# Learned-similarity top-k attention followed by a routed mixture of experts

A Trainium2 kernel in raw Bass, and a series of changes to it. Each change is traced through the code, then its result is given.

The kernel is written as one instruction stream per engine, ordered against each other by semaphores; many of its SBUF buffers are views into one `arena` tensor whose columns are reused from phase to phase. A first phase runs over 16 batches: VectorE and GpSimd form two layernorms, TensorE transposes and projects through PSUM, and ScalarE and VectorE copy the results out to SBUF. A second phase takes 32 steps per batch, in which ScalarE and VectorE share the `r1` rows, TensorE runs `layer2` and `layer3`, and VectorE picks the 25 best keys and does the attention, but for ScalarE's exponential, on rows that GpSimd gathers. A last phase runs the routed experts, 40 groups of slots, then the shared expert and the output, with each fp32 operand split into a high and a low part and three products added. Most semaphores of the first phase begin at `START`, which is 1, so a wait for `START + n` stands for n increments.

## The inputs

The reference program's inputs, by name, type and shape:

~~~text
L0_attn_x: float32 [16, 256, 256]
L0_attn_gamma: float32 [256]
L0_attn_beta: float32 [256]
L0_attn_W1: float32 [128, 256]
L0_attn_b1: float32 [128]
L0_attn_W2: float32 [64, 128]
L0_attn_b2: float32 [64]
L0_attn_W3: float32 [1, 64]
L0_attn_b3: float32 [1]
L0_attn_Wqkv: float32 [192, 256]
L0_attn_bqkv: float32 [192]
L0_attn_Wout: float32 [256, 64]
L0_attn_bout: float32 [256]
L0_ffn_router: float32 [256, 8]
L0_ffn_w_up_gate: float32 [8, 256, 352]
L0_ffn_w_down: float32 [8, 176, 256]
L0_ffn_shared_w_up_gate: float32 [256, 1408]
L0_ffn_shared_w_down: float32 [704, 256]
~~~

## The kernel

This version passes the check below. Parts that the changes do not touch are left out, as marked.

~~~python
import concourse.bass as bass
from concourse import mybir
from contextlib import ExitStack
def lsn_attention_moe_block(
    nc: bass.Bass,
    x_d: bass.AP,
    gamma_d: bass.AP,
    beta_d: bass.AP,
    w1t_d: bass.AP,
    b1_d: bass.AP,
    w2t_d: bass.AP,
    b2_d: bass.AP,
    w3_d: bass.AP,
    b3_d: bass.AP,
    wqkvt_d: bass.AP,
    bqkv_d: bass.AP,
    woutt_d: bass.AP,
    bout_d: bass.AP,
    router_d: bass.AP,
    wug_d: bass.AP,
    wdn_d: bass.AP,
    swug_d: bass.AP,
    swdn_d: bass.AP,
    out_d: bass.AP,
):
# ... lines 26 to 28 left out
    ALU = mybir.AluOpType
    ACT = mybir.ActivationFunctionType
    AX = mybir.AxisListType.X
    ds = bass.ds
    P = 128
    NB, S, D = x_d.shape
    DC = D // P
    NT = NB * S // P
    HALVES = S // P
    F1, G2 = w2t_d.shape
    KD = woutt_d.shape[0]
    HEADS, HD = 32, KD // 32
    TOPK = max(1, int(S * 0.1))
    ROUNDS = (TOPK + 7) // 8
    EPS = 1e-5
    SCALE = float(HD) ** -0.5
    E = router_d.shape[1]
    TOKENS = NB * S
    CAP = -(-TOKENS * 2 * 5 // (E * 4))
    SLOTS = E * CAP
    I = wdn_d.shape[1]
    TAIL = 64
    IM = I - TAIL
    J = swdn_d.shape[0]
    JC = (J - TAIL) // P
    LOWEST = -3.0e38
    UNIT = 4
    STEP_ROWS = 2 * UNIT
    STEPS = P // STEP_ROWS
    BSTEPS = HALVES * STEPS
# ... lines 59 to 61 left out
    NPE = CAP // P
    GPE = NPE // 2
    GB = 2 * GPE
    CT = 4
    NCH = NT // CT
    BEHIND = 3
    XE = 4
    RING = 4
    AHEAD = 2
    x_t = x_d.rearrange("b (h p) d -> p (b h) d", p=P)
    out_t = out_d.rearrange("b (h p) d -> p (b h) d", p=P)
    kv_dram = nc.dram_tensor("kv_rows", (TOKENS, 2 * KD), f32, kind="Internal").ap()
    slot_dram = nc.dram_tensor("slot_inputs", (SLOTS, D), f32, kind="Internal").ap()
    xn_dram = nc.dram_tensor("xn_rows", (P, TOKENS // P, D), f32, kind="Internal").ap()
    yslot_dram = nc.dram_tensor("slot_outputs", (SLOTS, D), f32, kind="Internal").ap()
    ctx = ExitStack()
    with ctx:
        def sb(name, shape, dt=f32):
            return ctx.enter_context(nc.sbuf_tensor(name, shape, dt))
        def sem(name):
            return ctx.enter_context(nc.semaphore(name))
# ... lines 83 to 101 left out
        ARENA = 39584
# ... lines 103 to 111 left out
        def under(n, *dims):
            taken[0] -= n
            return part(n, *dims)
        def part(n, *dims):
            at = taken[0]
            taken[0] = at + n
            assert taken[0] <= ARENA
            view = arena[:, at:at + n]
            if len(dims) == 1:
                return view.rearrange("p (a b) -> p a b", a=dims[0])
            if len(dims) == 2:
                return view.rearrange("p (a b c) -> p a b c", a=dims[0], b=dims[1])
            return view
# ... lines 125 to 142 left out
        KEPT = ARENA - NT * D
# ... lines 144 to 148 left out
        top8 = sb("top8", [P, ROUNDS, 8])
        idx8 = sb("idx8", [P, ROUNDS, 8], u32)
        gidx = sb("gidx", [P, 2, ROUNDS * 8], u32)
        smax = sb("smax", [P, HEADS])
        srec = sb("srec", [P, HEADS])
        off_diag = sb("off_diag", [P, HALVES, S])
        taken[0] = rows_base
        xn1s = part(HALVES * D, HALVES)
        xn2s = part(HALVES * D, HALVES)
        xT1s = part(DC * S, DC)
        xn2T = part(DC * S, DC)
        stats = part(2 * HALVES * 6, 2, HALVES)
        mv = part(2 * HALVES * 2, 2, HALVES)
        veps = part(2 * HALVES, 2)
        rstd = part(2 * HALVES, 2)
        neg_half = part(HALVES)
        taken[0] = rows_base + R1 * STEP_ROWS * S
        kvs = part(HALVES * 2 * KD, HALVES)
        zeros = part(SLOTS // P * D // NB)
        assert taken[0] <= attn_base
        taken[0] = attn_base
        w1t = part(DC * F1, DC)
        wqkvt = part(DC * 3 * KD, DC)
        bqkv = part(3 * KD)
        assert taken[0] <= attn_base + TOPK * 2 * KD
        taken[0] = attn_base + TOPK * 2 * KD
        logits = part(NT * E, NT)
        best = part(NT * E, NT)
        besti = part(NT * E, NT).bitcast(u32)
        expert = part(NT * 2, NT)
# ... lines 179 to 225 left out
        ps = ctx.enter_context(nc.psum_tensor("ps", [P, 8, 512], f32))
# ... lines 227 to 234 left out
        def ps_l2(n):
            return ps[:, 2 * (n % PS2):2 * (n % PS2) + 2, :]
        ps_hneg = [ps[:, 7, i * S:(i + 1) * S] for i in range(2)]
        ps_sim = ps[:, 6, :].rearrange("p (h n) -> p h n", h=HALVES)
        def ps_xt(g):
            bank = (7, 4)[g] if g < 2 else 6 + g % 2
            return ps[:, bank, :].rearrange("p (c n) -> p c n", c=DC)
        def ps_gate(g):
            return ps[0:IM, 2 * (g % 2), 0:256]
        def ps_up(g):
            return ps[0:IM, 2 * (g % 2) + 1, 0:256]
        def ps_tail(g):
            return ps[:, 2 * (g % 2), 256:512]
        def ps_down(g):
            return ps[:, 4 + g % 2, :].rearrange("p (n d) -> p n d", n=2)
# ... lines 250 to 329 left out
        START = 1
        started = [*ln_step, logits_ready, logits_saved, t1_ready, t2_ready, xT1s_ready, xn2T_ready, h_saved, qkv_ready, qkv_saved, kv_stored,
                   xT1_kept]
        FIRST_CONSTS, LATE_CONSTS = 16 * (5 + 2 * DC), 16 * 7
        LN = [3 * HALVES + 2, 3 * HALVES + 1]
        TS = 3 * ROUNDS - 1
        FOLDS = (12, 6, 3, 2, 1)
        SUBBED, PV_DONE = 4, 5
        AS = PV_DONE + len(FOLDS) + 2
        MADE = 11 + HALVES
        LAG = 3
        GATHER_AT = 9
        PREP = 2 * CT
        SM = JC + 1
        SLOTS_S = NCH * SM
        GROUPS = BSTEPS // 2
        COPY, MOVE = 17, 20
        def dve_rows(s):
            return (6, 7, 6, 3, 3, 7, 5, 4, 5, 2, 7, 6, 2, 2, 3, 6)[s % STEPS]
        passed = {name: sem(f"{name}_passed") for name in ("dve", "pe", "pool")}
        def wait_alone(eng, name, what, value):
            eng.wait_ge(what, value)
            eng.sem_inc(passed[name], 1)
        UG_HIGH = {GPE * e - 3: e for e in range(1, E)}
        UG_LOW = {GPE * e - 2: e for e in range(1, E)}
        DN_HIGH = {GPE * e: e for e in range(1, E)}
        DN_LOW = {GPE * e + 1: e for e in range(1, E)}
        ALL = GB * (E // 2)
        EXP_AT = 0
        SWUG_HIGH, SWUG_LOW = {29: 0, 31: 1}, {32: 0, 34: 1}
        SWDN_HIGH, SWDN_LOW = 34, 37
        EXP_GROUP = {5: NT - 4, 23: NT - 3}
        TOKENS_HIGH, TOKENS_LOW = 36, 38
        EXP_SLOT = {10: NT - 2, 33: NT - 1}
        def expert_gate_up(i):
            return [(wug[i], *(h[:, :, :] for h in wug_r[i]))]
        def expert_down(i):
            return [(wdn[i][rows, m, :], *(h[rows, m, :] for h in wdn_r[i])) for m, rows in enumerate((slice(0, IM), slice(TAIL, 2 * TAIL)))]
        def expert_activations(g):
            return [(rows, sge[g % 3][rows, m, :], *(h[rows, m, :] for h in hTe_r[g % BEHIND]))
                    for m, rows in enumerate((slice(0, IM), slice(TAIL, 2 * TAIL)))]
        def slot_rows(m):
            return slice(0, P) if m < JC else slice(KD, KD + TAIL)
        def ps_heads():
            return ps[0:KD, 3, :]
        def ps_out(n, tiles=1):
            return ps[:, 4 + n:4 + n + tiles, 0:D]
        block = ctx.enter_context(nc.Block())
        @block.sync
        def _(sp):
            def load_x(b):
                sp.dma_start(xn1[:, ds(b * HALVES, HALVES), :], x_t[:, ds(b * HALVES, HALVES), :]).then_inc(x_loaded, 16)
            def load_const(dst, src, done):
                sp.dma_start(dst, src).then_inc(done, 16)
            load_x(0)
            for s in started:
# ... lines 386 to 407 left out
            LOADS = 4
# ... lines 409 to 427 left out
            def stage(b):
                sp.dma_start(xstage[:, :, :], xn_dram[:, ds(b * HALVES, HALVES), :]).then_inc(staged, 16)
                sp.dma_start(istage[:, :], slot_put[:, ds(b * (HALVES * 2), HALVES * 2)]).then_inc(staged, 16)
# ... lines 431 to 435 left out
            def expert_rows(dram, g):
                return dram[ds(g // GPE * CAP, CAP), :].rearrange("(p n) d -> p n d", p=P)[:, 2 * (g % GPE):2 * (g % GPE) + 2, :]
            def load_gate_up(e):
                sp.dma_start(wug[e % 2], wug_d[ds(e, 1), :, :].rearrange("o (c p) m -> p (o c) m", p=P)).then_inc(wug_loaded[e % 2], 16)
# ... lines 440 to 445 left out
            def load_slots(g):
                sp.dma_start(xe[g % XE], expert_rows(slot_dram, g)).then_inc(xe_loaded[g % XE], 16)
            def store_group(g):
                sp.wait_ge(down_copied, g + 1)
                sp.dma_start(expert_rows(yslot_dram, g), oute[g % 2]).then_inc(y_stored[g % 2], 16)
# ... lines 451 to 456 left out
            SPLIT = 4
            SWUG_LOAD = 5
            SWDN_LOAD = SWUG_LOAD + 2 * DC * SPLIT
            WIDTH = 2 * J // SPLIT
            def load_shared_gate_up(c, j):
                sp.dma_start(swug[:, c, j * WIDTH:(j + 1) * WIDTH], swug_d[c * P:(c + 1) * P, j * WIDTH:(j + 1) * WIDTH])\
                  .then_inc(swug_loaded, 16)
# ... lines 464 to 510 left out
        def _(pool):
# ... lines 512 to 530 left out
            def inverse_root(b, r):
                pool.wait_ge(ln_step[r], START + b * LN[r] + (2 * HALVES + 1))
                nc.gpsimd.tensor_tensor(rstd[:, r, :], veps[:, r, :], neg_half, ALU.pow).then_inc(rstd_ready[r], 1)
# ... lines 534 to 540 left out
            def pace(b, op):
                if op % EVERY == 0:
                    wait_alone(pool, "pool", l2_done, b * BSTEPS + (BSTEPS + GATHER_AT + op * BSTEPS // ROW))
# ... lines 544 to 553 left out
            def hold(what, count):
                if count > held.get(what.name, 0):
                    held[what.name] = count
                    wait_alone(pool, "pool", what, count)
            def gather_turn(t, r):
                if t == NT - 4:
# ... lines 560 to 562 left out
                return gu_done, GATHER_GROUP[t] + r * 5 // 8
            def gather_tile(b, h, first, paced, rows=range(TOPK)):
                t = b * HALVES + h
                wait_alone(pool, "pool", idx_ready, t + 1)
                if not first:
                    wait_alone(pool, "pool", attn_step, (t - 2) * AS + PV_DONE)
                for r in rows:
                    if r and r < paced:
                        pace(b, h * (ROW - TOPK) + r)
                    if r >= paced and t >= NT - 4:
                        hold(*gather_turn(t, r))
                    pool.indirect_dma_start(
                        out=kvg[:, h, r, :], out_offset=None, in_=kv_dram,
                        in_offset=bass.IndirectOffsetOnAxis(ap=gidx[:, h, r:r + 1], axis=0)).then_inc(gathered[h], 16)
            def split_expert(parts, loaded, count, done):
                pool.wait_ge(loaded, count)
                for i, (raw, high, low) in enumerate(parts):
                    nc.gpsimd.tensor_copy(high, raw).then_inc(we_high[0], 1)
                    wait_alone(pool, "pool", we_high[0], done + (i + 1))
                    nc.gpsimd.tensor_tensor(low, raw, high.bitcast(f32), ALU.subtract).then_inc(we_low[0], 1)
                    wait_alone(pool, "pool", we_low[0], done + (i + 1))
            def zero_pads():
                pool.wait_ge(l2_done, NB * BSTEPS)
                for high, low in (*wdn_r, *hTe_r):
                    nc.gpsimd.memset(high[0:TAIL, 1, :].bitcast(f32), 0.0).then_inc(pads_zeroed, 1)
                    nc.gpsimd.memset(low[0:TAIL, 1, :].bitcast(f32), 0.0).then_inc(pads_zeroed, 1)
            def add_residual(c):
                pool.wait_ge(resid_loaded, (c + 1) * 32)
                if c >= 2:
                    pool.wait_ge(out_stored[c % 2], c // 2 * 32)
                nc.gpsimd.tensor_tensor(fin[c % 2], resid, xnb, ALU.add).then_inc(resid_ready, 1)
                pool.wait_ge(resid_ready, 2 * c + 1)
                nc.gpsimd.tensor_tensor(fin[c % 2], fin[c % 2], bout[:, :].unsqueeze(1).to_broadcast([P, CT, D]), ALU.add)\
                    .then_inc(resid_ready, 1)
            GATHER_GROUP = {NT - 3: 0, NT - 2: 16, NT - 1: 32}
            IN_GROUPS = 13
            EARLY = 5
            EVERY = 1
            ROW = HALVES * TOPK + 4
# ... lines 602 to 612 left out
            gather_tile(NB - 2, 0, False, 0)
            wait_alone(pool, "pool", gathered[0], (NB - 1) * (16 * TOPK))
            split_expert(expert_gate_up(0), wug_loaded[0], 16, 0)
            split_expert(expert_down(0), wdn_loaded[0], 32, 1)
            zero_pads()
            gather_tile(NB - 2, 1, False, 0)
            gather_tile(NB - 1, 0, False, 0)
            gather_tile(NB - 1, 1, False, 0, range(IN_GROUPS + 7))
            add_residual(0)
            gather_tile(NB - 1, 1, False, 0, range(IN_GROUPS + 7, TOPK))
            def output_turn(c, i):
                if c == 0:
                    return 4 + i * 3 // 4
                return (10, 15, 20, 25, 30, 36, 42)[c - 1] + i * 5 // 8
            def gather_outputs(c):
                if c == 0:
                    pool.wait_ge(down_done, ALL)
                    pool.wait_ge(y_stored[0], 16 * ALL // 2)
                    pool.wait_ge(y_stored[1], 16 * ALL // 2)
                if c >= 2:
                    pool.wait_ge(prep_step, (c - 1) * PREP)
                for n in range(CT):
                    for k in range(2):
# ... lines 636 to 645 left out
        def _(pe):
            pe.wait_ge(made, MADE)
            def transpose_first(b):
                pe.wait_ge(ln_step[0], START + b * LN[0] + (LN[0] - 1))
                pe.wait_ge(xT1_kept, START + b)
                for h in range(HALVES):
                    for c in range(DC):
# ... lines 653 to 662 left out
            def transpose_second(b):
                pe.wait_ge(ln_step[1], START + b * LN[1] + LN[1])
                pe.wait_ge(xn2T_ready, START + b * DC)
                for h in range(HALVES):
                    for c in range(DC):
                        last = nc.tensor.transpose(ps_t2[:, c, h * P:(h + 1) * P], xn2s[:, h, c * P:(c + 1) * P], ident[:, :])
                last.then_inc(t2_ready, 1)
            def project(b):
                pe.wait_ge(xn2T_ready, START + b * DC + DC)
                pe.wait_ge(h_saved, START + b * 2)
                for c in range(DC):
                    last = nc.tensor.matmul(ps_h, w1t[:, c, :], xn2T[:, c, :], start=(c == 0), stop=(c == DC - 1))
                last.then_inc(h_ready, 1)
                pe.wait_ge(qkv_saved, START + b * 2)
                for h in range(HALVES):
                    for c in range(DC):
                        last = nc.tensor.matmul(ps_qkv[:, h, 0:3 * KD], xn2T[:, c, h * P:(h + 1) * P], wqkvt[:, c, :],
                                                start=(c == 0), stop=(c == DC - 1))
                last.then_inc(qkv_ready, 1)
            transpose_first(0)
            pe.wait_ge(first_loaded, FIRST_CONSTS)
            router_logits(0)
            with pe.Fori(0, NB - 1) as b:
                transpose_first(b + 1)
                transpose_second(b)
                router_logits(b + 1)
                project(b)
            transpose_second(NB - 1)
            project(NB - 1)
            pe.wait_ge(h_saved, START + 2 * NB)
            pe.wait_ge(qkv_saved, START + 2 * NB)
            pe.wait_ge(late_loaded, LATE_CONSTS)
            def count_choices():
                pe.wait_ge(hot_ready, 1)
                hv = hots.rearrange("p t e -> p (t e)")
                nc.tensor.matmul(ps[:, 7, 0:NT * E], earlier[:, :], hv, start=True, stop=True)
                nc.tensor.matmul(ps[:, 7, NT * E:2 * NT * E], ones[:, :], hv, start=True, stop=True).then_inc(counts_ready, 1)
            def layer2(n):
                pe.wait_ge(r1_dve, n + 1)
                pe.wait_ge(r1_act, n + 1)
                if n >= PS2:
                    pe.wait_ge(r2_done, n - PS2 + 1)
                for u in range(2):
                    for v in range(2):
                        last = nc.tensor.matmul(ps_l2(n)[v * G2:(v + 1) * G2, u, :], w2t[:, :],
                                                r1[:, n % R1, 4 * u + 2 * v:4 * u + 2 * v + 2, :], start=True, stop=True)
                last.then_inc(l2_done, 1)
            def layer3(steps, s):
                pe.wait_ge(r2_done, steps)
# ... lines 712 to 715 left out
                        last = nc.tensor.matmul(ps[32 * c:32 * c + 32, 6, :], w3win[:, at:at + 32],
                                                r2[:, (first + c // 2) % R2, 512 * (c % 2):512 * (c % 2) + 512],
                                                start=(q == 0), stop=(q == GROUPS - 1))
                    last.then_inc(l3_done, 1)
            for n in range(NB * BSTEPS):
                b, s = divmod(n, BSTEPS)
                layer2(n)
                if n == 10:
                    count_choices()
                if n == STEPS:
                    pe.wait_ge(route_done, 1)
                if s % L3_STEPS == 1 and n > 1:
                    if s == L3_STEPS + 1 and b:
                        pe.wait_ge(sim_taken, b)
                    layer3(n - 1, (s - 1 - L3_STEPS) % BSTEPS)
            def products(to, weights, moving, first, last_one):
                for i, (a, b) in enumerate(((0, 0), (0, 1), (1, 0))):
                    mm = nc.tensor.matmul(to, weights[a], moving[b], start=(first and i == 0), stop=(last_one and i == 2))
                return mm
            def transpose_slots(g):
                if g == 1:
                    pe.wait_ge(r2_done, NB * BSTEPS - 2)
                if g == 2:
                    pe.wait_ge(sim_taken, NB)
# ... lines 740 to 782 left out
            def transpose_heads(c):
                for n in range(CT):
                    last = nc.tensor.transpose(ps_heads()[:, n * P:(n + 1) * P], qao[:, c * CT + n, :], ident[:, :])
                last.then_inc(aoT_done, 1)
# ... lines 787 to 805 left out
            def shared_down(q):
# ... lines 807 to 812 left out
                if q == 0:
                    pe.wait_ge(down_copied, ALL)
                if m == 0 and c:
                    pe.wait_ge(down_taken, 2 * c)
# ... lines 817 to 827 left out
            for q in range(SLOTS_S - BEHIND, SLOTS_S):
                shared_down(q)
        def step_rows(s):
            return [P * (k % 2) + 32 * (2 * (s % 2) + k // UNIT) + 2 * (s // 2) + k // 2 % 2 for k in range(STEP_ROWS)]
        @block.scalar
        def _(act):
            act.wait_ge(made, 5)
            nc.scalar.activation(smax[:, 0:1], ones[:, 0:1], ACT.Copy)
            def keep_first(b):
                act.wait_ge(ln_step[0], START + b * LN[0] + (LN[0] - 1))
                nc.scalar.activation(xn1[:, ds(b * HALVES, HALVES), :], xn1s, ACT.Copy).then_inc(ln_step[0], 1)
                act.wait_ge(t1_ready, START + b + 1)
                act.wait_ge(logits_ready, START + b)
                nc.scalar.activation(xT1s, ps_t1, ACT.Copy).then_inc(xT1s_ready, 1)
                nc.scalar.activation(xT1[:, :, ds(b * S, S)], ps_t1, ACT.Copy).then_inc(xT1_kept, 1)
            def keep_second(b):
                act.wait_ge(t2_ready, START + b + 1)
                act.wait_ge(qkv_ready, START + b)
                for c in range(DC):
                    nc.scalar.activation(xn2T[:, c, :], ps_t2[:, c, :], ACT.Identity, scale=gamma[:, c:c + 1],
                                         bias=beta[:, c:c + 1]).then_inc(xn2T_ready, 1)
                act.wait_ge(h_ready, b + 1)
                nc.scalar.activation(hneg[:, ds(b * S, S)], ps_h, ACT.Copy, scale=-1.0).then_inc(h_saved, 1)
                nc.scalar.activation(hb[:, ds(b * S, S)], ps_h, ACT.Identity, bias=b1[:, 0:1]).then_inc(h_saved, 1)
            keep_first(0)
            act.wait_ge(first_loaded, FIRST_CONSTS)
            with act.Fori(0, NB - 1) as b:
                keep_first(b + 1)
                keep_second(b)
            keep_second(NB - 1)
            act.wait_ge(late_loaded, LATE_CONSTS)
            act.wait_ge(qkv_ready, START + NB)
            act.wait_ge(h_saved, START + 2 * NB)
            act.wait_ge(xT1_kept, START + NB)
            def relu1(b, i, s, first):
                n = b * BSTEPS + s
                if n >= R1:
                    act.wait_ge(l2_done, n - R1 + 1)
                if s == 0:
                    act.wait_ge(batch_copied, b + 1)
                    if not first:
                        act.wait_ge(batch_moved, b)
                for k in range(dve_rows(s), STEP_ROWS):
                    at = step_rows(s)[k]
                    last = nc.scalar.activation(r1[:, n % R1, k, :], hneg_now[i] if first else ps_hneg[i], ACT.Relu,
                                                bias=hb_now[i][:, at:at + 1])
                last.then_inc(r1_act, 1)
            def move_next(b, i, first):
                act.wait_ge(batch_copied, b + 2)
                if first:
                    act.wait_ge(route_done, 1)
                nc.scalar.activation(ps_hneg[1 - i], hneg_now[1 - i], ACT.Copy).then_inc(batch_moved, 1)
            def relu2(n):
                act.wait_ge(l2_done, n + 1)
                if n == 0:
                    act.wait_ge(slots_zeroed, 16 * NB)
                    act.wait_ge(kv_stored, START + 16 * NB)
                    act.wait_ge(xn_spilled, 16 * NB)
                if n >= R2:
                    act.wait_ge(l3_done, (n - R2) // 2 + 1)
                nc.scalar.activation(r2[:, n % R2, :].rearrange("p (u n) -> p u n", u=2), ps_l2(n), ACT.Relu, bias=b2[:, 0:1]).then_inc(r2_done, 1)
            def exp_scores(t):
                act.wait_ge(attn_step, t * AS + SUBBED)
                nc.scalar.activation(pve[:, :, KD:KD + HEADS], sc, ACT.Exp, scale=SCALE).then_inc(exp_ready, 1)
            for b in range(NB):
                for s in range(BSTEPS):
                    n = b * BSTEPS + s
                    relu1(b, b % 2, s, b == 0)
                    if s == MOVE and b < NB - 1:
                        move_next(b, b % 2, b == 0)
                    if n == 9:
                        act.wait_ge(dlog_ready, 1)
                        nc.scalar.activation(edlog, dlog, ACT.Exp).then_inc(exp_routed, 1)
                    if n >= LAG:
# ... lines 902 to 906 left out
            def gate_up_high(e):
                act.wait_ge(wug_loaded[e % 2], (e // 2 + 1) * 16)
                for raw, high, low in expert_gate_up(e % 2):
                    nc.scalar.activation(high, raw, ACT.Copy).then_inc(we_high[e % 2], 1)
            def down_high(e):
                act.wait_ge(wdn_loaded[e % 2], (e // 2 + 1) * 32)
                for raw, high, low in expert_down(e % 2):
                    nc.scalar.activation(high, raw, ACT.Copy).then_inc(we_high[e % 2], 1)
            def shared_gate_up_high(c):
                act.wait_ge(swug_loaded, 128)
                nc.scalar.activation(swug_r[0][:, c, :], swug[:, c, :], ACT.Copy).then_inc(shared_high, 1)
            def shared_down_high():
                act.wait_ge(swdn_loaded, 16 * (JC + 2))
                nc.scalar.activation(swdn_r[0][:, :, :], swdn, ACT.Copy).then_inc(shared_high, 1)
            def tokens_high(c):
                if c >= 2:
                    act.wait_ge(sgu_done, (c - 1) * SM)
                if c == 1:
                    act.wait_ge(down_done, ALL)
                nc.scalar.activation(xT_r[c % 2][0][:, :, :], xT1[:, :, c * (CT * P):(c + 1) * (CT * P)], ACT.Copy).then_inc(xT_high, 1)
            def slots_high(g):
                act.wait_ge(xt_done, g + 1)
                if g == 0:
                    act.wait_ge(l2_done, NB * BSTEPS)
                if g > AHEAD:
                    act.wait_ge(gu_done, g - AHEAD)
# ... lines 933 to 980 left out
            def slot_high(q):
                rows = slot_rows(q % SM)
                act.wait_ge(smul_done, q + 1)
                nc.scalar.activation(hTs_r[q % RING][0][rows, :], sgs[q % 2][rows], ACT.Copy).then_inc(shigh_done, 1)
            def heads_high(c):
                act.wait_ge(aoT_done, c + 1)
                nc.scalar.activation(hTs_r[(c * SM + JC) % RING][0][0:KD, :], ps_heads(), ACT.Copy).then_inc(aoT_high, 1)
# ... lines 988 to 1004 left out
        def _(dve):
            def tokens(b, h):
                return xn1[:, ds(b * HALVES + h, 1), :].rearrange("p o d -> p (o d)")
            def statistics(*which):
                for b, r in which:
                    dve.wait_ge(ln_step[r], START + b * LN[r])
                    if r:
                        dve.wait_ge(ln_step[0], START + (b + 1) * LN[0])
                    for h in range(HALVES):
                        nc.vector.bn_stats(stats[:, r, h, :], tokens(b, h)).then_inc(ln_step[r], 1)
                for h in range(HALVES):
                    for b, r in which:
                        wait_alone(dve, "dve", ln_step[r], START + b * LN[r] + (HALVES + h))
                        nc.vector.bn_aggr(mv[:, r, h, :], stats[:, r, h, :]).then_inc(ln_step[r], 1)
                for b, r in which:
                    dve.wait_ge(ln_step[r], START + b * LN[r] + 2 * HALVES)
                    nc.vector.tensor_scalar(veps[:, r, :], mv[:, r, :, 1], EPS, None, ALU.add).then_inc(ln_step[r], 1)
            def normalize(b, r):
                dve.wait_ge(rstd_ready[r], b + 1)
                dve.wait_ge(t2_ready if r else t1_ready, START + b)
                for h in range(HALVES):
                    nc.vector.tensor_scalar((xn2s if r else xn1s)[:, h, :], tokens(b, h), mv[:, r, h, 0:1],
                                            rstd[:, r, h:h + 1], ALU.subtract, ALU.mult).then_inc(ln_step[r], 1)
            def save_logits(b):
                dve.wait_ge(logits_ready, START + b + 1)
                nc.vector.tensor_copy(logits[:, ds(b * HALVES, HALVES), :], ps_logit).then_inc(logits_saved, 1)
            def save_projections(b):
                dve.wait_ge(qkv_ready, START + b + 1)
                nc.vector.tensor_tensor(qao[:, ds(b * HALVES, HALVES), :], ps_qkv[:, :, 0:KD],
                                        bqkv[:, 0:KD].unsqueeze(1).to_broadcast([P, HALVES, KD]), ALU.add).then_inc(qkv_saved, 1)
                dve.wait_ge(kv_stored, START + b * 16)
                nc.vector.tensor_tensor(kvs, ps_qkv[:, :, KD:3 * KD],
                                        bqkv[:, KD:3 * KD].unsqueeze(1).to_broadcast([P, HALVES, 2 * KD]), ALU.add)\
                    .then_inc(qkv_saved, 1)
            dve.wait_ge(x_loaded, 16)
            statistics((0, 0))
            normalize(0, 0)
            def both_layernorms(b):
                dve.wait_ge(x_loaded, b * 16 + 32)
                statistics((b + 1, 0), (b, 1))
                normalize(b + 1, 0)
                normalize(b, 1)
                save_logits(b)
            both_layernorms(0)
            dve.wait_ge(first_loaded, FIRST_CONSTS)
            with dve.Fori(1, NB - 1) as b:
                both_layernorms(b)
                save_projections(b - 1)
            statistics((NB - 1, 1))
            normalize(NB - 1, 1)
            save_logits(NB - 1)
            save_projections(NB - 2)
            save_projections(NB - 1)
            steps = [0]
            def link(ins):
                steps[0] += 1
                ins.then_inc(route_step, 1)
                dve.wait_ge(route_step, steps[0])
            ROUTED = NT // 4
            def route(s):
                if 2 <= s < 6:
                    for t in range((s - 2) * ROUTED, (s - 1) * ROUTED):
                        nc.vector.max(best[:, t, :], logits[:, t, :]).then_inc(route_step, 1)
                        steps[0] += 1
                if s == 6:
# ... lines 1070 to 1076 left out
                if s == 10:
                    dve.wait_ge(route_step, steps[0])
                    link(nc.vector.tensor_copy(expert, besti[:, :, 0:2]))
                    for k in range(2):
                        link(nc.vector.tensor_tensor(hot[k], iota8[:, :].unsqueeze(1).to_broadcast([P, NT, E]),
                                                     expert[:, :, k:k + 1].to_broadcast([P, NT, E]), ALU.is_equal))
                    nc.vector.tensor_tensor(hots, hot[0], hot[1], ALU.add).then_inc(hot_ready, 1)
                w0 = route_w[:, :, 0:1].rearrange("p t o -> p (t o)")
                w1 = route_w[:, :, 1:2].rearrange("p t o -> p (t o)")
# ... lines 1086 to 1109 left out
            dve.wait_ge(made, MADE)
            dve.wait_ge(late_loaded, LATE_CONSTS)
            dve.wait_ge(qkv_saved, START + 2 * NB)
            dve.wait_ge(logits_saved, START + NB)
            dve.wait_ge(h_saved, START + 2 * NB)
            dve.wait_ge(xT1_kept, START + NB)
            def copy_batch(b, i):
                nc.vector.tensor_copy(h_now[i], h_both[:, :, ds(b * S, S)]).then_inc(batch_copied, 1)
            def relu1_begin(n):
                if n >= R1:
                    dve.wait_ge(l2_done, n - R1 + 1)
            def relu1_row(b, i, s, k):
                at = step_rows(s)[k]
                row = nc.vector.tensor_scalar(r1[:, (b * BSTEPS + s) % R1, k, :], hneg_now[i], hb_now[i][:, at:at + 1], 0.0, ALU.add, ALU.max)
                if k == dve_rows(s) - 1:
                    row.then_inc(r1_dve, 1)
            def zs(h):
                return [z_late if h else z0, z1, z0, z1]
            def take_sims(b):
                dve.wait_ge(l3_done, b * GROUPS + GROUPS)
                nc.vector.scalar_tensor_tensor(z_both, ps_sim, b3[:, 0:1], off_diag[:, :, :], ALU.add, ALU.mult).then_inc(sim_taken, 1)
            def topk_max(t, h, r, b):
                if r == 0:
                    wait_alone(dve, "dve", sim_taken, b + 1)
                else:
                    wait_alone(dve, "dve", topk_step, t * TS + 3 * r)
                nc.vector.max(top8[:, r, :], zs(h)[r]).then_inc(topk_step, 1)
            def topk_find(t, h, r):
                wait_alone(dve, "dve", topk_step, t * TS + (3 * r + 1))
                if r < ROUNDS - 1:
                    nc.vector.match_replace(zs(h)[r + 1], top8[:, r, :], zs(h)[r], LOWEST).then_inc(topk_step, 1)
                nc.vector.max_index(idx8[:, r, :], top8[:, r, :], zs(h)[r]).then_inc(topk_step, 1)
            def topk_rows(t, h, b):
                dve.wait_ge(topk_step, t * TS + TS)
                nc.vector.tensor_scalar(gidx[:, h, :], idx8[:, :, :].rearrange("p r k -> p (r k)"), batch_row[:, ds(b, 1)], None, ALU.add)\
                    .then_inc(idx_ready, 1)
            def weigh(t, h, n, first=False):
                if not first:
                    dve.wait_ge(attn_step, t * AS)
                dve.wait_ge(gathered[h], n * (16 * TOPK))
                nc.vector.tensor_tensor(prod, kvg[:, h, :, 0:KD], qao[:, ds(t, 1), :].to_broadcast([P, TOPK, KD]), ALU.mult)\
                    .then_inc(attn_step, 1)
            def add_pairs(t):
                dve.wait_ge(attn_step, t * AS + 1)
                nc.vector.tensor_tensor(sc.rearrange("p r h -> p (r h)"),
                                        prod.rearrange("p r (h d) -> p (r h) d", d=2)[:, :, 0],
                                        prod.rearrange("p r (h d) -> p (r h) d", d=2)[:, :, 1], ALU.add).then_inc(attn_step, 1)
            def find_max(t):
                dve.wait_ge(attn_step, t * AS + 2)
                nc.vector.tensor_reduce(smax[:, :], sc.rearrange("p r h -> p h r"), AX, ALU.max).then_inc(attn_step, 1)
            def less_max(t):
                dve.wait_ge(attn_step, t * AS + 3)
                nc.vector.tensor_tensor(sc, sc, smax[:, :].unsqueeze(1).to_broadcast([P, TOPK, HEADS]), ALU.subtract)\
                    .then_inc(attn_step, 1)
# ... lines 1164 to 1169 left out
            def fold(t, i):
                n = FOLDS[i]
                rows = TOPK - sum(FOLDS[:i])
                dve.wait_ge(attn_step, t * AS + (PV_DONE + i))
                nc.vector.tensor_tensor(pve[:, 0:n, :], pve[:, 0:n, :], pve[:, rows - n:rows, :], ALU.add).then_inc(attn_step, 1)
            def invert(t):
                dve.wait_ge(attn_step, t * AS + (AS - 2))
                nc.vector.reciprocal(srec[:, :], pve[:, 0, KD:KD + HEADS]).then_inc(attn_step, 1)
            def scale(t):
                dve.wait_ge(attn_step, t * AS + (AS - 1))
                nc.vector.tensor_tensor(qao[:, ds(t, 1), :].rearrange("p o (h d) -> p (o h) d", d=2),
                                        pve[:, 0, 0:KD].rearrange("p (h d) -> p h d", d=2),
                                        srec[:, :].unsqueeze(2).to_broadcast([P, HEADS, 2]), ALU.mult).then_inc(attn_step, 1)
            TAKE, TOP = 5, 6
            def pair_batch(b, i, done):
                if done == 0:
                    copy_batch(0, 0)
                dve.wait_ge(batch_copied, b + 1)
                for s in range(BSTEPS):
                    h, s16 = s // STEPS, s % STEPS
                    r = s16 - TOP
                    topk, early, late = done > 0, done == 2 or (done == 1 and h) or (done == 3 and not h), done > 1
                    found, found_b = b * HALVES + (h - 2), b - 1
                    scored, scored_h, scored_n = b * HALVES + (h - 3), 1 - h, b + (h - 1)
                    summed = b * HALVES + (h - 4)
                    if done == 0 and s < STEPS:
                        route(s)
                    relu1_begin(b * BSTEPS + s)
                    for k in range(dve_rows(s)):
                        relu1_row(b, i, s, k)
                        if k == 0:
                            if s == COPY and done < 3:
                                copy_batch(b + 1, 1 - i)
                            if topk and s == TAKE:
                                take_sims(found_b)
                            if topk and 0 <= r < ROUNDS:
                                topk_max(found, h, r, found_b)
                            if topk and r == ROUNDS:
                                topk_rows(found, h, found_b)
                            if late and s16 == 3:
                                times_values(summed, h)
                            if late and s16 == 4:
                                fold(summed, 0)
                            if late and s16 == 10:
                                fold(summed, 1)
                            if late and s16 == 11:
                                fold(summed, 3)
                            if early and s16 == 13:
                                add_pairs(scored)
                            if early and s16 == 14:
                                find_max(scored)
                            if early and s16 == 15:
                                less_max(scored)
                        if k == 1:
                            if early and s16 == 12:
                                weigh(scored, scored_h, scored_n, done == 1)
                        if k == min(2, dve_rows(s) - 1):
                            if topk and 0 <= r < ROUNDS:
                                topk_find(found, h, r)
                            if late and s16 == 10:
                                fold(summed, 2)
                            if late and s16 == 11:
                                fold(summed, 4)
                        if k == min(3, dve_rows(s) - 1):
                            if late and s16 == 11:
                                invert(summed)
                        if k == min(4, dve_rows(s) - 1):
                            if late and s16 == 11:
                                scale(summed)
# ... lines 1239 to 1242 left out
            pair_batch(NB - 1, 1, 3)
            def split_low(parts, high_done, done, low_done):
                for i, (raw, high, low) in enumerate(parts):
                    dve.wait_ge(high_done, done + (i + 1))
                    nc.vector.tensor_tensor(low, raw, high.bitcast(f32), ALU.subtract).then_inc(low_done, 1)
            def tokens_low(c):
# ... lines 1249 to 1252 left out
            def slots_low(g):
                dve.wait_ge(xt_high, g + 1)
                x = xTe_r[g % (AHEAD + 1)]
                nc.vector.tensor_tensor(x[1][:, :, :], ps_xt(g), x[0][:, :, :].bitcast(f32), ALU.subtract).then_inc(xt_low, 1)
# ... lines 1257 to 1266 left out
            def last_topk(t, *rounds):
                for r in rounds:
                    topk_max(t, t % 2, r, NB - 1)
                    topk_find(t, t % 2, r)
                    if r == ROUNDS - 1:
                        topk_rows(t, t % 2, NB - 1)
            TOPK_AT = {5: (NT - 2, 0), 12: (NT - 2, 1), 14: (NT - 2, 2), 15: (NT - 2, 3), 22: (NT - 1, 0), 29: (NT - 1, 1), 30: (NT - 1, 2, 3)}
            ATTENTION_AT = {g: (t, i) for t, groups in ((NT - 4, (0, 1, 2, 4, 7, 9, 10, 12)), (NT - 3, (17, 19, 20, 22, 24, 25, 27, 29)))
                            for i, g in enumerate(groups)}
            ATTENTION_SLOT = {q: (t, i) for t, slots in ((NT - 2, (0, 1, 6, 7, 12, 13, 18, 19)), (NT - 1, (24, 25, 30, 31, 36, 37, 42, 43)))
                              for i, q in enumerate(slots)}
            WEIGH_SLOT = {(NCH - 1) * SM + 3: (NCH - 2, (0, 1)), (NCH - 1) * SM + 4: (NCH - 2, (2, 3)), (NCH - 1) * SM + JC: (NCH - 1, (0, 1))}
            for c in range(NCH - 2):
                WEIGH_SLOT[c * SM + SM + 4] = (c, (0, 1))
# ... lines 1281 to 1338 left out
            def heads_low(c):
                high, low = hTs_r[(c * SM + JC) % RING]
                dve.wait_ge(aoT_high, c + 1)
                nc.vector.tensor_tensor(low[0:KD, :], ps_heads(), high[0:KD, :].bitcast(f32), ALU.subtract).then_inc(aoT_low, 1)
# ... lines 1343 to 1354 left out
            def add_down(c, b, done):
                dve.wait_ge(sdown_done, 2 * c + (b + 1))
                nc.vector.tensor_tensor(fin[c % 2][:, 2 * b:2 * b + 2, :], ps_out(2 * b, 2), fin[c % 2][:, 2 * b:2 * b + 2, :], ALU.add)\
                    .then_inc(done, 1)
# ... lines 1359 to 1385 left out
_PRE = "L0_attn_"
_INS = [("L0_attn_x", False), ("L0_attn_gamma", False), ("L0_attn_beta", False), ("L0_attn_W1", True), ("L0_attn_b1", False),
# ... lines 1388 to 1391 left out
_OUTS = [((16, 256, 256), "float32")]
def kernel(**inputs):
# ... lines 1394 to 1399 left out
    for name, transposed in _INS:
# ... lines 1401 to 1409 left out
        args.append(nc.dram_tensor(f"in_{name}_dram", a.shape, _mybir.dt.from_np(a.dtype), kind="ExternalInput").ap())
    for i, (shape, dtype) in enumerate(_OUTS):
        dt = _mybir.dt.from_np(_np.dtype(dtype))
        args.append(nc.dram_tensor(f"out_{i}_dram", shape, dt, kind="ExternalOutput").ap())
# ... lines 1414 to 1418 left out
~~~

## The check

Each version is built for the chip and then run in the instruction-level simulator with its race detector on. The run must end, and the outputs must be finite and agree with the reference within bounds. A version can fail by a data race (a PSUM bank conflict among them), a semaphore race, a deadlock, NaN or inf, wrong values, a read of memory that it has not written, or a refusal by the build. The simulator fills memory that was never written with NaN and refuses most reads of bytes that still belong to an earlier tile.

## Change 1, to the kernel above

~~~diff
--- before.py
+++ after.py
@@ -152,7 +152,14 @@
         smax = sb("smax", [P, HEADS])
         srec = sb("srec", [P, HEADS])
         off_diag = sb("off_diag", [P, HALVES, S])
-        taken[0] = rows_base
+        taken[0] = rows_base + R1 * STEP_ROWS * S
+        kvs = part(HALVES * 2 * KD, HALVES)
+        zeros = part(SLOTS // P * D // NB)
+        assert taken[0] <= attn_base
+        taken[0] = attn_base
+        w1t = part(DC * F1, DC)
+        wqkvt = part(DC * 3 * KD, DC)
+        bqkv = part(3 * KD)
         xn1s = part(HALVES * D, HALVES)
         xn2s = part(HALVES * D, HALVES)
         xT1s = part(DC * S, DC)
@@ -162,14 +169,6 @@
         veps = part(2 * HALVES, 2)
         rstd = part(2 * HALVES, 2)
         neg_half = part(HALVES)
-        taken[0] = rows_base + R1 * STEP_ROWS * S
-        kvs = part(HALVES * 2 * KD, HALVES)
-        zeros = part(SLOTS // P * D // NB)
-        assert taken[0] <= attn_base
-        taken[0] = attn_base
-        w1t = part(DC * F1, DC)
-        wqkvt = part(DC * 3 * KD, DC)
-        bqkv = part(3 * KD)
         assert taken[0] <= attn_base + TOPK * 2 * KD
         taken[0] = attn_base + TOPK * 2 * KD
         logits = part(NT * E, NT)
@@ -337,6 +336,7 @@
         SUBBED, PV_DONE = 4, 5
         AS = PV_DONE + len(FOLDS) + 2
         MADE = 11 + HALVES
+        ROWS_AHEAD = 2
         LAG = 3
         GATHER_AT = 9
         PREP = 2 * CT
@@ -689,8 +689,7 @@
                 project(b)
             transpose_second(NB - 1)
             project(NB - 1)
-            pe.wait_ge(h_saved, START + 2 * NB)
-            pe.wait_ge(qkv_saved, START + 2 * NB)
+            pe.wait_ge(xT1_kept, START + NB)
             pe.wait_ge(late_loaded, LATE_CONSTS)
             def count_choices():
                 pe.wait_ge(hot_ready, 1)
@@ -872,6 +871,27 @@
                     last = nc.scalar.activation(r1[:, n % R1, k, :], hneg_now[i] if first else ps_hneg[i], ACT.Relu,
                                                 bias=hb_now[i][:, at:at + 1])
                 last.then_inc(r1_act, 1)
+            def keep_second(b, ahead=0):
+                act.wait_ge(t2_ready, START + b + 1)
+                act.wait_ge(qkv_ready, START + b)
+                for c in range(DC):
+                    nc.scalar.activation(xn2T[:, c, :], ps_t2[:, c, :], ACT.Identity, scale=gamma[:, c:c + 1],
+                                         bias=beta[:, c:c + 1]).then_inc(xn2T_ready, 1)
+                for s in range(ahead):
+                    relu1(0, 0, s, True)
+                act.wait_ge(h_ready, b + 1)
+                nc.scalar.activation(hneg[:, ds(b * S, S)], ps_h, ACT.Copy, scale=-1.0).then_inc(h_saved, 1)
+                nc.scalar.activation(hb[:, ds(b * S, S)], ps_h, ACT.Identity, bias=b1[:, 0:1]).then_inc(h_saved, 1)
+            keep_first(0)
+            act.wait_ge(first_loaded, FIRST_CONSTS)
+            with act.Fori(0, NB - 1) as b:
+                keep_first(b + 1)
+                keep_second(b)
+            keep_second(NB - 1, ROWS_AHEAD)
+            act.wait_ge(late_loaded, LATE_CONSTS)
+            act.wait_ge(qkv_ready, START + NB)
+            act.wait_ge(h_saved, START + 2 * NB)
+            act.wait_ge(xT1_kept, START + NB)
             def move_next(b, i, first):
                 act.wait_ge(batch_copied, b + 2)
                 if first:
@@ -892,7 +912,8 @@
             for b in range(NB):
                 for s in range(BSTEPS):
                     n = b * BSTEPS + s
-                    relu1(b, b % 2, s, b == 0)
+                    if n >= ROWS_AHEAD:
+                        relu1(b, b % 2, s, b == 0)
                     if s == MOVE and b < NB - 1:
                         move_next(b, b % 2, b == 0)
                     if n == 9:
@@ -1036,6 +1057,23 @@
                 nc.vector.tensor_tensor(kvs, ps_qkv[:, :, KD:3 * KD],
                                         bqkv[:, KD:3 * KD].unsqueeze(1).to_broadcast([P, HALVES, 2 * KD]), ALU.add)\
                     .then_inc(qkv_saved, 1)
+            def copy_batch(b, i):
+                nc.vector.tensor_copy(h_now[i], h_both[:, :, ds(b * S, S)]).then_inc(batch_copied, 1)
+            def relu1_begin(n):
+                if n >= R1:
+                    dve.wait_ge(l2_done, n - R1 + 1)
+            def relu1_row(b, i, s, k):
+                at = step_rows(s)[k]
+                row = nc.vector.tensor_scalar(r1[:, (b * BSTEPS + s) % R1, k, :], hneg_now[i], hb_now[i][:, at:at + 1], 0.0, ALU.add, ALU.max)
+                if k == dve_rows(s) - 1:
+                    row.then_inc(r1_dve, 1)
+            def rows_ahead():
+                dve.wait_ge(h_saved, START + 2)
+                copy_batch(0, 0)
+                dve.wait_ge(batch_copied, 1)
+                for s in range(ROWS_AHEAD):
+                    for k in range(dve_rows(s)):
+                        relu1_row(0, 0, s, k)
             dve.wait_ge(x_loaded, 16)
             statistics((0, 0))
             normalize(0, 0)
@@ -1054,6 +1092,7 @@
             normalize(NB - 1, 1)
             save_logits(NB - 1)
             save_projections(NB - 2)
+            rows_ahead()
             save_projections(NB - 1)
             steps = [0]
             def link(ins):
@@ -1113,16 +1152,6 @@
             dve.wait_ge(logits_saved, START + NB)
             dve.wait_ge(h_saved, START + 2 * NB)
             dve.wait_ge(xT1_kept, START + NB)
-            def copy_batch(b, i):
-                nc.vector.tensor_copy(h_now[i], h_both[:, :, ds(b * S, S)]).then_inc(batch_copied, 1)
-            def relu1_begin(n):
-                if n >= R1:
-                    dve.wait_ge(l2_done, n - R1 + 1)
-            def relu1_row(b, i, s, k):
-                at = step_rows(s)[k]
-                row = nc.vector.tensor_scalar(r1[:, (b * BSTEPS + s) % R1, k, :], hneg_now[i], hb_now[i][:, at:at + 1], 0.0, ALU.add, ALU.max)
-                if k == dve_rows(s) - 1:
-                    row.then_inc(r1_dve, 1)
             def zs(h):
                 return [z_late if h else z0, z1, z0, z1]
             def take_sims(b):
@@ -1182,10 +1211,8 @@
                                         srec[:, :].unsqueeze(2).to_broadcast([P, HEADS, 2]), ALU.mult).then_inc(attn_step, 1)
             TAKE, TOP = 5, 6
             def pair_batch(b, i, done):
-                if done == 0:
-                    copy_batch(0, 0)
                 dve.wait_ge(batch_copied, b + 1)
-                for s in range(BSTEPS):
+                for s in range(0 if done else ROWS_AHEAD, BSTEPS):
                     h, s16 = s // STEPS, s % STEPS
                     r = s16 - TOP
                     topk, early, late = done > 0, done == 2 or (done == 1 and h) or (done == 3 and not h), done > 1
~~~

The change moves the layernorm buffers, computes two steps of r1 rows before the last projections are saved, adds keep_second and its driving loop below relu1, and replaces two TensorE waits. Two things are to be checked: whether the scalar stream issues keep_first and keep_second once per batch, and whether layer2 writes its PSUM banks only after the last reads of ps_h and ps_qkv.

The lines added below `relu1` define `keep_second` anew and then call `keep_first(0)`, an `act.Fori(0, NB - 1)` loop and `keep_second(NB - 1, ROWS_AHEAD)`. The diff removes none of ScalarE's lines above `relu1`, where the same calls already stand, the last without `ROWS_AHEAD`, so ScalarE goes through all 16 batches twice. In the first run `keep_first` of batch 15 waited for `t1_ready` at 17 and `logits_ready` at 16.

In the second run `keep_first(0)` writes the 512 columns of `xT1s`. The loop's `keep_first` of batch 1 writes them again after `act.wait_ge(logits_ready, START + b)`, here 2. That count, like those it waits for on `ln_step[0]` and `t1_ready`, was posted before the second run began, so no semaphore orders the two writes: a data race. `xn1` is spoilt too, since its batch 0 receives the `xn1s` rows of batch 15.

At `layer2` a second fault may lie, if its banks hold `ps_qkv`, whose place is not printed. `rows_ahead()` brings `r1_dve` to 2 before `save_projections(NB - 1)` reads `ps_qkv`, and the wait on `xT1_kept` does not cover that read. It would be met later: `layer2(0)` needs `r1_act`, first raised inside the second run's last `keep_second`.

Verdict: it fails with a data race.

Result: the version failed with a data race.

~~~text
RaceCondition: Single-core race (core 0)
WRITE(arena) without proper synchronization with prior op WRITE(arena) which is Activation instruction #115, but this WRITE is only synchronized with Activation instructions through #113.
Prior Instruction I-10211 : ACT Activation wait:S[logits_ready]>=1 out=[dt.float32@arena_set+22336:[[39584, 128], [1, 512]]] in=[dt.float32@ps_set:[[4096, 128], [1, 512]], 0, 1, 0] func=ActivationFunctionType.Copy  update:S[xT1s_ready]++1
Current Instruction I-10243 : ACT Activation wait:S[logits_ready]>=R[Activation_tmp_10240] out=[dt.float32@arena_set+22336:[[39584, 128], [1, 512]]] in=[dt.float32@ps_set:[[4096, 128], [1, 512]], 0, 1, 0] func=ActivationFunctionType.Copy  update:S[xT1s_ready]++1
~~~

## Change 2, to the kernel above

~~~diff
--- before.py
+++ after.py
@@ -689,8 +689,7 @@
                 project(b)
             transpose_second(NB - 1)
             project(NB - 1)
-            pe.wait_ge(h_saved, START + 2 * NB)
-            pe.wait_ge(qkv_saved, START + 2 * NB)
+            pe.wait_ge(xT1_kept, START + NB)
             pe.wait_ge(late_loaded, LATE_CONSTS)
             def count_choices():
                 pe.wait_ge(hot_ready, 1)
~~~

The change replaces the TensorE waits on h_saved and qkv_saved ahead of the layer loop with one wait on xT1_kept. Two things are to be checked: whether the r1_dve and r1_act waits in layer2 follow the last reads of ps_h and ps_qkv, and whether xT1_kept reaches START + NB only after the last read of ps_t1.

`ps_h` is read in `keep_second`, whose two copies each raise `h_saved`; `ps_qkv` is read in `save_projections`, whose two adds each raise `qkv_saved`. Over 16 batches both go from 1 to 33. Ahead of its first `relu1_row`, VectorE executes `dve.wait_ge(qkv_saved, START + 2 * NB)` and `dve.wait_ge(h_saved, START + 2 * NB)`, both for 33, so all 32 increments of each must have arrived. ScalarE also waits for `h_saved` at 33 before `relu1`. The first TensorE write past the changed line is `layer2(0)`, which waits for `r1_dve` and `r1_act` at 1. Those counts exist only after every read of both buffers has completed.

`xT1_kept` rises once per `keep_first`, on the second copy from `ps_t1`; the Trainium skill's PSUM page gives ScalarE's queue as strict FIFO, so the `xT1s` copy precedes it. The value 17 needs all 16 batches. Batch 15 needs `t1_ready` at 17 and `logits_ready` at 16, from `transpose_first(15)` and `router_logits(14)`, which TensorE issues in its loop, ahead of the new wait. The wait is met.

Verdict: it passes the check.

Result: the version passed the check.

## Change 3, on top of change 2

~~~diff
--- before.py
+++ after.py
@@ -152,7 +152,14 @@
         smax = sb("smax", [P, HEADS])
         srec = sb("srec", [P, HEADS])
         off_diag = sb("off_diag", [P, HALVES, S])
-        taken[0] = rows_base
+        taken[0] = rows_base + R1 * STEP_ROWS * S
+        kvs = part(HALVES * 2 * KD, HALVES)
+        zeros = part(SLOTS // P * D // NB)
+        assert taken[0] <= attn_base
+        taken[0] = attn_base
+        w1t = part(DC * F1, DC)
+        wqkvt = part(DC * 3 * KD, DC)
+        bqkv = part(3 * KD)
         xn1s = part(HALVES * D, HALVES)
         xn2s = part(HALVES * D, HALVES)
         xT1s = part(DC * S, DC)
@@ -162,14 +169,6 @@
         veps = part(2 * HALVES, 2)
         rstd = part(2 * HALVES, 2)
         neg_half = part(HALVES)
-        taken[0] = rows_base + R1 * STEP_ROWS * S
-        kvs = part(HALVES * 2 * KD, HALVES)
-        zeros = part(SLOTS // P * D // NB)
-        assert taken[0] <= attn_base
-        taken[0] = attn_base
-        w1t = part(DC * F1, DC)
-        wqkvt = part(DC * 3 * KD, DC)
-        bqkv = part(3 * KD)
         assert taken[0] <= attn_base + TOPK * 2 * KD
         taken[0] = attn_base + TOPK * 2 * KD
         logits = part(NT * E, NT)
@@ -337,6 +336,7 @@
         SUBBED, PV_DONE = 4, 5
         AS = PV_DONE + len(FOLDS) + 2
         MADE = 11 + HALVES
+        ROWS_AHEAD = 2
         LAG = 3
         GATHER_AT = 9
         PREP = 2 * CT
@@ -718,6 +718,9 @@
                     last.then_inc(l3_done, 1)
             for n in range(NB * BSTEPS):
                 b, s = divmod(n, BSTEPS)
+                if n == 1:
+                    pe.wait_ge(h_saved, START + 2 * NB)
+                    pe.wait_ge(qkv_saved, START + 2 * NB)
                 layer2(n)
                 if n == 10:
                     count_choices()
@@ -871,6 +874,27 @@
                     last = nc.scalar.activation(r1[:, n % R1, k, :], hneg_now[i] if first else ps_hneg[i], ACT.Relu,
                                                 bias=hb_now[i][:, at:at + 1])
                 last.then_inc(r1_act, 1)
+            def keep_second(b, ahead=0):
+                act.wait_ge(t2_ready, START + b + 1)
+                act.wait_ge(qkv_ready, START + b)
+                for c in range(DC):
+                    nc.scalar.activation(xn2T[:, c, :], ps_t2[:, c, :], ACT.Identity, scale=gamma[:, c:c + 1],
+                                         bias=beta[:, c:c + 1]).then_inc(xn2T_ready, 1)
+                for s in range(ahead):
+                    relu1(0, 0, s, True)
+                act.wait_ge(h_ready, b + 1)
+                nc.scalar.activation(hneg[:, ds(b * S, S)], ps_h, ACT.Copy, scale=-1.0).then_inc(h_saved, 1)
+                nc.scalar.activation(hb[:, ds(b * S, S)], ps_h, ACT.Identity, bias=b1[:, 0:1]).then_inc(h_saved, 1)
+            keep_first(0)
+            act.wait_ge(first_loaded, FIRST_CONSTS)
+            with act.Fori(0, NB - 1) as b:
+                keep_first(b + 1)
+                keep_second(b)
+            keep_second(NB - 1, ROWS_AHEAD)
+            act.wait_ge(late_loaded, LATE_CONSTS)
+            act.wait_ge(qkv_ready, START + NB)
+            act.wait_ge(h_saved, START + 2 * NB)
+            act.wait_ge(xT1_kept, START + NB)
             def move_next(b, i, first):
                 act.wait_ge(batch_copied, b + 2)
                 if first:
@@ -891,7 +915,8 @@
             for b in range(NB):
                 for s in range(BSTEPS):
                     n = b * BSTEPS + s
-                    relu1(b, b % 2, s, b == 0)
+                    if n >= ROWS_AHEAD:
+                        relu1(b, b % 2, s, b == 0)
                     if s == MOVE and b < NB - 1:
                         move_next(b, b % 2, b == 0)
                     if n == 9:
@@ -1035,6 +1060,23 @@
                 nc.vector.tensor_tensor(kvs, ps_qkv[:, :, KD:3 * KD],
                                         bqkv[:, KD:3 * KD].unsqueeze(1).to_broadcast([P, HALVES, 2 * KD]), ALU.add)\
                     .then_inc(qkv_saved, 1)
+            def copy_batch(b, i):
+                nc.vector.tensor_copy(h_now[i], h_both[:, :, ds(b * S, S)]).then_inc(batch_copied, 1)
+            def relu1_begin(n):
+                if n >= R1:
+                    dve.wait_ge(l2_done, n - R1 + 1)
+            def relu1_row(b, i, s, k):
+                at = step_rows(s)[k]
+                row = nc.vector.tensor_scalar(r1[:, (b * BSTEPS + s) % R1, k, :], hneg_now[i], hb_now[i][:, at:at + 1], 0.0, ALU.add, ALU.max)
+                if k == dve_rows(s) - 1:
+                    row.then_inc(r1_dve, 1)
+            def rows_ahead():
+                dve.wait_ge(h_saved, START + 2)
+                copy_batch(0, 0)
+                dve.wait_ge(batch_copied, 1)
+                for s in range(ROWS_AHEAD):
+                    for k in range(dve_rows(s)):
+                        relu1_row(0, 0, s, k)
             dve.wait_ge(x_loaded, 16)
             statistics((0, 0))
             normalize(0, 0)
@@ -1053,6 +1095,7 @@
             normalize(NB - 1, 1)
             save_logits(NB - 1)
             save_projections(NB - 2)
+            rows_ahead()
             save_projections(NB - 1)
             steps = [0]
             def link(ins):
@@ -1112,16 +1155,6 @@
             dve.wait_ge(logits_saved, START + NB)
             dve.wait_ge(h_saved, START + 2 * NB)
             dve.wait_ge(xT1_kept, START + NB)
-            def copy_batch(b, i):
-                nc.vector.tensor_copy(h_now[i], h_both[:, :, ds(b * S, S)]).then_inc(batch_copied, 1)
-            def relu1_begin(n):
-                if n >= R1:
-                    dve.wait_ge(l2_done, n - R1 + 1)
-            def relu1_row(b, i, s, k):
-                at = step_rows(s)[k]
-                row = nc.vector.tensor_scalar(r1[:, (b * BSTEPS + s) % R1, k, :], hneg_now[i], hb_now[i][:, at:at + 1], 0.0, ALU.add, ALU.max)
-                if k == dve_rows(s) - 1:
-                    row.then_inc(r1_dve, 1)
             def zs(h):
                 return [z_late if h else z0, z1, z0, z1]
             def take_sims(b):
@@ -1181,10 +1214,8 @@
                                         srec[:, :].unsqueeze(2).to_broadcast([P, HEADS, 2]), ALU.mult).then_inc(attn_step, 1)
             TAKE, TOP = 5, 6
             def pair_batch(b, i, done):
-                if done == 0:
-                    copy_batch(0, 0)
                 dve.wait_ge(batch_copied, b + 1)
-                for s in range(BSTEPS):
+                for s in range(0 if done else ROWS_AHEAD, BSTEPS):
                     h, s16 = s // STEPS, s % STEPS
                     r = s16 - TOP
                     topk, early, late = done > 0, done == 2 or (done == 1 and h) or (done == 3 and not h), done > 1
~~~

The change moves the layernorm buffers, computes two steps of r1 rows early, adds keep_second and its driving loop below relu1, and puts the h_saved and qkv_saved waits before layer2(1). Two things are to be checked: whether layer2(0) writes only PSUM banks without pending reads of ps_h or ps_qkv, and whether the scalar stream issues keep_first and keep_second once per batch.

`layer2(0)` writes `ps_l2(0)`, banks 0 and 1, once `r1_dve` and `r1_act` reach 1. `r1_act` is raised only in `relu1`, and the first `relu1` calls sit in the added `keep_second(NB - 1, ROWS_AHEAD)`. What ScalarE issues before that call therefore comes ahead of any `layer2` write, and it decides the outcome.

The version it starts from already runs `keep_first(0)`, the `act.Fori(0, NB - 1)` loop and `keep_second(NB - 1)` above `relu1`. The diff adds the same sequence below `relu1` and deletes none of it, so each batch is kept twice. At the repeat, `keep_first(0)` copies `ps_t1` into `xT1s`, and the first loop trip copies into the same 512 columns for batch 1. Between them stand waits for `ln_step[0]` at 16, `t1_ready` at 3 and `logits_ready` at 2. The first pass had already seen 128, 17 and 16, so none shows that the earlier copy finished. The two writes of `xT1s` race.

A later fault may follow: `h_saved` is already 33, so the wait before `layer2(1)` does not cover the repeated reads of `ps_h`.

Verdict: it fails with a data race.

Result: the version failed with a data race.

~~~text
RaceCondition: Single-core race (core 0)
WRITE(arena) without proper synchronization with prior op WRITE(arena) which is Activation instruction #115, but this WRITE is only synchronized with Activation instructions through #113.
Prior Instruction I-10213 : ACT Activation wait:S[logits_ready]>=1 out=[dt.float32@arena_set+22336:[[39584, 128], [1, 512]]] in=[dt.float32@ps_set:[[4096, 128], [1, 512]], 0, 1, 0] func=ActivationFunctionType.Copy  update:S[xT1s_ready]++1
Current Instruction I-10245 : ACT Activation wait:S[logits_ready]>=R[Activation_tmp_10242] out=[dt.float32@arena_set+22336:[[39584, 128], [1, 512]]] in=[dt.float32@ps_set:[[4096, 128], [1, 512]], 0, 1, 0] func=ActivationFunctionType.Copy  update:S[xT1s_ready]++1
~~~
